# A change to a kernel

A Trainium2 kernel in Tile for eight cores. Each change is traced through the code before it is run; then its result is given, and at the end why.

## The inputs

From the reference program:

~~~python
kernel_name = 'mk_flamingo_gated_d1_seqx_r4_3b7e6b'
~~~

The reference program's inputs, by name, type and shape, before any split over the cores:

~~~text
x: bfloat16 [32, 112, 256]
ctx_1024: bfloat16 [32, 375, 256]
g_xattn: bfloat16 [1]
g_ffn: bfloat16 [1]
L0_xattn_Wq: bfloat16 [256, 256]
L0_xattn_bq: bfloat16 [256]
L0_xattn_Wk: bfloat16 [256, 256]
L0_xattn_bk: bfloat16 [256]
L0_xattn_Wv: bfloat16 [256, 256]
L0_xattn_bv: bfloat16 [256]
L0_xattn_Wo: bfloat16 [256, 256]
L0_xattn_bo: bfloat16 [256]
L0_ffn_w_router: bfloat16 [8, 256]
L0_ffn_w1: bfloat16 [8, 256, 352]
L0_ffn_w2: bfloat16 [8, 352, 256]
L0_ffn_w3: bfloat16 [8, 256, 352]
~~~

## The kernel

This version passes the check below.

~~~python
from concourse import bass, mybir
from concourse.kernels.custom_comms.operand import get_peer_info
from concourse.libnrt import PhysicalAddress, logical_to_physical_core_id
F32 = mybir.dt.float32
BF = mybir.dt.bfloat16
F16 = mybir.dt.float16
I32 = mybir.dt.int32
AF = mybir.ActivationFunctionType
OP = mybir.AluOpType
ET = mybir.EngineType
NB, T, D, KT, KP = 4, 112, 256, 3, 125
E, H = 8, 352
def input_shard_spec():
    c = ("core_a", "core_b", "hbm")
    return {"x": (c, None, None), "ctx_1024": (c, None, None)}
def kernel(tc, ins, outs):
    nc = tc.nc
    x, ctx, out = ins["x"], ins["ctx_1024"], outs[0]
    p = "L0_xattn_"
    with (
        tc.sbuf_pool(name="const", bufs=1) as cst,
        tc.sbuf_pool(name="big", bufs=1) as big,
        tc.sbuf_pool(name="work", bufs=2) as wk,
        tc.sbuf_pool(name="small", bufs=4) as sw,
        tc.psum_pool(name="psS", bufs=2) as psS,
        tc.psum_pool(name="psO", bufs=1) as psO,
        tc.psum_pool(name="psM", bufs=3) as psM,
        tc.manual_schedule(engines={ET.PE, ET.Activation, ET.DVE, ET.Pool, ET.SP}),
    ):
        x_sb = big.tile([T, NB, D], BF, name="x_sb")
        ctx_sb = [big.tile([KP, KT, D], BF, name=f"ctx_sb{b}") for b in range(NB)]
        W = {n: cst.tile([128, 2, D], BF, name=n) for n in ("Wk", "Wq", "Wv", "Wo")}
        rows = cst.tile([1, 3, D], BF, name="rows")
        grow = cst.tile([1, 2], BF, name="grow")
        wr_sb = cst.tile([E, D], BF, name="wr_sb")
        w1 = cst.tile([128, E * 2 * H + 32], BF, name="w1")
        w3 = cst.tile([128, E * 2 * H + 32], BF, name="w3")
        w2 = cst.tile([128, E, 3, D], BF, name="w2")
        def load_w(q, n):
            q.dma_start(out=W[n][:], in_=ins[p + n].rearrange("(k p) c -> p k c", p=128))
        def load_ctx(q, b):
            q.dma_start(out=ctx_sb[b][:], in_=ctx[b].rearrange("(p k) d -> p k d", k=KT))
        def load_row(q, dst, n):
            q.dma_start(out=dst, in_=ins[n].rearrange("(o c) -> o c", o=1))
        load_ctx(nc.sync, 0)
        nc.scalar.dma_start(out=x_sb[:, 0], in_=x[0])
        load_w(nc.sync, "Wk")
        load_row(nc.scalar, rows[:, 0], p + "bq")
        load_w(nc.scalar, "Wq")
        load_w(nc.sync, "Wv")
        nc.sync.dma_start(out=x_sb[:, 1:], in_=x[1:].rearrange("b t d -> t b d"))
        load_ctx(nc.sync, 1)
        load_row(nc.sync, grow[:, 0:1], "g_xattn")
        load_row(nc.sync, grow[:, 1:2], "g_ffn")
        load_row(nc.sync, rows[:, 1], p + "bv")
        load_row(nc.sync, rows[:, 2], p + "bo")
        load_w(nc.sync, "Wo")
        nc.sync.dma_start(out=wr_sb[:], in_=ins["L0_ffn_w_router"][:, :])
        load_ctx(nc.sync, 2)
        load_ctx(nc.sync, 3)
        for e0 in range(0, E, 2):
            es = slice(e0, e0 + 2)
            for w, n in ((w1, "L0_ffn_w1"), (w3, "L0_ffn_w3")):
                nc.sync.dma_start(out=w[:, e0 * 2 * H:(e0 + 2) * 2 * H].rearrange("p (e k h) -> p e k h", e=2, k=2),
                                  in_=ins[n][es].rearrange("e (k p) h -> p e k h", p=128))
            if e0 % 4 == 0:
                e4 = slice(e0, e0 + 4)
                for k in range(2):
                    nc.sync.dma_start(out=w2[:, e4, k], in_=ins["L0_ffn_w2"][e4, k * 128:(k + 1) * 128].rearrange("e p c -> p e c"))
                nc.sync.dma_start(out=w2[:96, e4, 2], in_=ins["L0_ffn_w2"][e4, 256:352].rearrange("e p c -> p e c"))
        idb = cst.tile([128, 128], BF, name="idb")
        nc.gpsimd.memset(idb[:], 0.0)
        nc.gpsimd.affine_select(out=idb[:], in_=idb[:], compare_op=OP.not_equal, fill=1.0, base=0,
                                pattern=[[-1, 128]], channel_multiplier=1)
        pi = cst.tile([128, 1], I32, name="pi")
        nc.gpsimd.iota(pi[:], pattern=[[0, 1]], base=0, channel_multiplier=1)
        onesb = cst.tile([1, 128], BF, name="onesb")
        nc.vector.memset(onesb[:], 1.0)
        onesh = cst.tile([1, T], F16, name="onesh")
        nc.vector.memset(onesh[:], 1.0)
        mhalf = cst.tile([T, NB], F32, name="mhalf")
        nc.vector.memset(mhalf[:], -0.5)
        zb = cst.tile([128, 128], BF, name="zb")
        nc.vector.memset(zb[:], 0.0)
        ebase = cst.tile([T, E], F32, name="ebase")
        nc.vector.memset(ebase[:], 2.718281828459045)
        warm = cst.tile([T, 2], F32, name="warm")
        nc.scalar.activation(warm[:], mhalf[:, :2], AF.Exp)
        ctxT = big.tile([128, 2, NB, KT, 128], BF, name="ctxT")
        nc.vector.memset(ctxT[:, :, :, :, KP:], 0.0)
        idh = cst.tile([128, 128], F16, name="idh")
        nc.vector.tensor_copy(idh[:], idb[:])
        nc.vector.tensor_scalar(pi[:], pi[:], 4, 3, OP.arith_shift_right, OP.bitwise_and)
        msk = cst.tile([128, 4], F32, name="msk")
        for v in range(4):
            nc.vector.tensor_scalar(msk[:, v:v + 1], pi[:], float(v), 0.25, OP.is_equal, OP.mult)
        mk4 = cst.tile([128, 4, T], F16, name="mk4")
        nc.vector.tensor_copy(mk4[:], msk[:].unsqueeze(2).broadcast_to([128, 4, T]))
        kT = big.tile([128, 2, NB, KT, 128], BF, name="kT")
        V = big.tile([128, NB, KT, 16, 17], BF, name="V")
        qm = big.tile([128, NB, 2, 4, T], F16, name="qm")
        P = [[big.tile([128, 16 * T + 16], BF, name=f"P{i}{k}") for k in range(KT)] for i in range(2)]
        xb = big.tile([T, NB, D], F32, name="xb")
        x1 = big.tile([T, NB, D], F32, name="x1")
        xfT = big.tile([128, 2, NB, T], F16, name="xfT")
        gate = big.tile([T, NB, E], F32, name="gate")
        wrT = cst.tile([128, 2, E], BF, name="wrT")
        mine = [big.tile([T, D], BF, name=f"mine{b}") for b in range(NB)]
        cols = cst.tile([128, 2], F32, name="cols")
        tg = cst.tile([128, 2], F32, name="tg")
        live = {}
        def ln_stats(src, tag):
            st = wk.tile([T, 6], F32, name="st" + tag)
            mv = wk.tile([T, 2], F32, name="mv" + tag)
            nc.vector.bn_stats(st[:], src)
            nc.vector.bn_aggr(mv[:], st[:])
            rs = wk.tile([T, 1], F32, name="rs" + tag)
            nc.gpsimd.tensor_scalar(rs[:], mv[:, 1:2], 1e-5, None, OP.add)
            nc.gpsimd.tensor_tensor(rs[:], rs[:], mhalf[:, :1], OP.pow)
            return mv, rs
        def ln_apply(eng, dst, src, mv, rs):
            eng.tensor_scalar(dst, src, mv[:, 0:1], rs[:, 0:1], OP.subtract, OP.mult)
        def q_ln(b):
            live["ln1", b] = ln_stats(x_sb[:, b], "a")
        def q_apply(b):
            mv, rs = live["ln1", b]
            xn = wk.tile([T, D], F16, name="xn")
            ln_apply(nc.vector, xn[:], x_sb[:, b], mv, rs)
            live["xn", b] = xn
        def q_tr(b):
            xp = psM.tile([128, 2, T], F16, name="m")
            for k in range(2):
                nc.tensor.transpose(xp[:, k], live["xn", b][:, k * 128:(k + 1) * 128], idh[:T, :T])
            xnT = wk.tile([128, 2, T], F16, name="xnT")
            nc.vector.tensor_copy(xnT[:], xp[:])
            live["xnT", b] = xnT
        def q_proj(b, gs, act=False):
            qp = psM.tile([128, 2, T], F32, name="m")
            q = wk.tile([128, 2, T], F16, name="q")
            for g in gs:
                for k in range(2):
                    nc.tensor.matmul(qp[:, g], lhsT=W["Wq"][:, k, g * 128:(g + 1) * 128], rhs=live["xnT", b][:, k],
                                     start=k == 0 and g == gs[0], stop=k == 1, skip_group_check=True)
            for g in gs:
                if act:
                    nc.scalar.activation(q[:, g], qp[:, g], AF.Identity, bias=cols[:, g:g + 1])
                else:
                    nc.vector.tensor_scalar(q[:, g], qp[:, g], cols[:, g:g + 1], None, OP.add)
            for g in gs:
                nc.vector.tensor_tensor(qm[:, b, g], q[:, g].unsqueeze(1).broadcast_to([128, 4, T]), mk4[:], OP.mult)
        def ctx_tr(b, k, act=False):
            cp = psM.tile([128, KT, 128], BF, name="m")
            for t in range(KT):
                nc.tensor.transpose(cp[:, t, :KP], ctx_sb[b][:, t, k * 128:(k + 1) * 128], idb[:KP, :KP])
            if act:
                nc.scalar.activation(ctxT[:, k, b, :, :KP], cp[:, :, :KP], AF.Copy)
            else:
                nc.vector.tensor_copy(ctxT[:, k, b, :, :KP], cp[:, :, :KP])
        def k_proj(b, g, act=False):
            kp = psM.tile([128, KT, 128], F32, name="m")
            for k in range(2):
                nc.tensor.matmul(kp[:], lhsT=W["Wk"][:, k, g * 128:(g + 1) * 128], rhs=ctxT[:, k, b], start=k == 0, stop=k == 1)
            if act:
                nc.scalar.activation(kT[:, g, b], kp[:], AF.Copy)
            else:
                nc.vector.tensor_copy(kT[:, g, b], kp[:])
        def v_proj(b, t):
            vp = psM.tile([128, 16, 16], F32, name="m")
            for k in range(2):
                nc.tensor.matmul(vp[:], lhsT=ctxT[:, k, b, t], rhs=W["Wv"][:, k], start=k == 0, stop=k == 1)
            nc.scalar.activation(V[:, b, t, :, :16], vp[:], AF.Copy)
        def scores(b, t, g):
            s = psS.tile([128, 2, 512], F32, name="s")
            for r in range(2):
                rr = slice(r * 64, r * 64 + 64)
                nc.tensor.matmul(s[:, r, :4 * T], lhsT=kT[rr, g, b, t], rhs=qm[rr, b, g], start=True, stop=True)
            nc.scalar.activation(
                P[b % 2][t][:, g * 8 * T:(g + 1) * 8 * T].rearrange("p (r c) -> p r c", r=2),
                s[:, :, :4 * T], AF.Exp)
        def av(b, t):
            if t == 0:
                live["o", b] = psO.tile([128, 16, 17], F32, name="o")
            o = live["o", b]
            for h in range(16):
                nc.tensor.matmul(o[:, h], lhsT=P[b % 2][t][:KP, h * T:h * T + 128], rhs=V[:KP, b, t, h],
                                 start=(t == 0 and h == 0), stop=t == KT - 1, skip_group_check=True)
            if t == KT - 1:
                rs = sw.tile([T, 16, 1], F32, name="rs")
                nc.vector.reciprocal(rs[:], o[:T, :, 16:17])
                on = wk.tile([T, 16, 16], F16, name="on")
                nc.vector.tensor_tensor(on[:], o[:T, :, :16], rs[:].broadcast_to([T, 16, 16]), OP.mult)
                live["on", b] = on
        def o_tr(b):
            onf = live["on", b][:].rearrange("p h d -> p (h d)")
            op = psM.tile([128, 2, T], F16, name="m")
            for k in range(2):
                nc.tensor.transpose(op[:, k], onf[:, k * 128:(k + 1) * 128], idh[:T, :T])
            oT = wk.tile([128, 2, T], F16, name="oT")
            nc.vector.tensor_copy(oT[:], op[:])
            live["oT", b] = oT
        def o_proj(b):
            oT = live["oT", b]
            ap = psM.tile([T, D], F32, name="m")
            for k in range(2):
                nc.tensor.matmul(ap[:], lhsT=oT[:, k], rhs=W["Wo"][:, k], start=k == 0, stop=k == 1)
            nc.vector.scalar_tensor_tensor(x1[:, b], ap[:], tg[:T, 0:1], xb[:, b], OP.mult, OP.add)
            mv, rs = ln_stats(x1[:, b], "b")
            xf = wk.tile([T, D], F16, name="xf")
            ln_apply(nc.gpsimd, xf[:], x1[:, b], mv, rs)
            live["xf", b] = xf
        def xf_tr(b):
            fp = psM.tile([128, 2, T], F16, name="m")
            for k in range(2):
                nc.tensor.transpose(fp[:, k], live["xf", b][:, k * 128:(k + 1) * 128], idh[:T, :T])
            nc.vector.tensor_copy(xfT[:, :, b], fp[:])
        def router(b):
            lp = psM.tile([T, E], F32, name="m")
            for k in range(2):
                nc.tensor.matmul(lp[:], lhsT=xfT[:, k, b], rhs=wrT[:, k], start=k == 0, stop=k == 1)
            l = sw.tile([T, E], F32, name="l")
            nc.vector.tensor_copy(l[:], lp[:])
            m8 = sw.tile([T, 8], F32, name="m8")
            nc.vector.max(m8[:], l[:])
            ex = sw.tile([T, E], F32, name="ex")
            nc.vector.tensor_scalar(ex[:], l[:], m8[:, 0:1], None, OP.subtract)
            nc.gpsimd.tensor_tensor(ex[:], ebase[:], ex[:], OP.pow)
            live["r", b] = l, m8, ex
        def gates(b):
            l, m8, ex = live["r", b]
            sm = sw.tile([T, 1], F32, name="sm")
            nc.vector.reduce_sum(sm[:], ex[:], axis=mybir.AxisListType.X)
            nc.vector.reciprocal(sm[:], sm[:])
            nc.vector.scalar_tensor_tensor(ex[:], l[:], m8[:, 1:2], ex[:], OP.is_ge, OP.mult)
            nc.vector.tensor_scalar(gate[:, b], ex[:], sm[:], tg[:T, 1:2], OP.mult, OP.mult)
        wp = psS.tile([128, 2, 512], F32, name="s")
        for i in range(24):
            nc.tensor.matmul(wp[:, 0, :128], lhsT=zb[:], rhs=zb[:], start=True, stop=True)
        q_ln(0)
        for i in range(2):
            for k in range(KT):
                nc.gpsimd.memset(P[i][k][:, 16 * T:], 0.0)
        nc.gpsimd.memset(V[:, :, :, :, 16:17], 1.0)
        nc.gpsimd.memset(w1[:, E * 2 * H:], 0.0)
        nc.gpsimd.memset(w3[:, E * 2 * H:], 0.0)
        ctx_tr(0, 0)
        ctx_tr(0, 1, act=True)
        q_apply(0)
        cp = psO.tile([128, 2], F32, name="o")
        for i in range(2):
            nc.tensor.matmul(cp[:, i:i + 1], lhsT=rows[:, 0, i * 128:(i + 1) * 128], rhs=onesb[:, :1],
                             start=i == 0, stop=True, skip_group_check=True)
        nc.vector.tensor_copy(cols[:], cp[:])
        q_tr(0)
        k_proj(0, 0, act=True)
        q_proj(0, (0,), act=True)
        k_proj(0, 1, act=True)
        q_proj(0, (1,), act=False)
        def once(i):
            if i == 4:
                gp = psM.tile([128, 2], F32, name="m")
                nc.tensor.matmul(gp[:], lhsT=onesb[:], rhs=grow[:], start=True, stop=True)
                nc.scalar.activation(tg[:], gp[:], AF.Tanh)
            elif i == 5:
                bvc = psM.tile([128, 2], F32, name="m")
                for k in range(2):
                    nc.tensor.matmul(bvc[:, k:k + 1], lhsT=rows[:, 1, k * 128:(k + 1) * 128], rhs=onesb[:, :1],
                                     start=k == 0, stop=True, skip_group_check=True)
                bvs = cst.tile([128, 2], BF, name="bvs")
                nc.vector.tensor_copy(bvs[:], bvc[:])
                live["bvs"] = bvs
            elif i == 6:
                bvs = live["bvs"]
                bp = psM.tile([1, D], F32, name="m")
                for k in range(2):
                    nc.tensor.matmul(bp[:], lhsT=bvs[:, k:k + 1], rhs=W["Wo"][:, k], start=k == 0, stop=k == 1)
                brow = cst.tile([1, D], F16, name="brow")
                nc.vector.tensor_tensor(brow[:], bp[:], rows[:, 2], OP.add)
                live["brow"] = brow
            elif i == 7:
                bb = psM.tile([T, D], F32, name="m")
                nc.tensor.matmul(bb[:], lhsT=onesh[:], rhs=live["brow"][:], start=True, stop=True)
                bbs = cst.tile([T, D], F32, name="bbs")
                nc.vector.tensor_scalar(bbs[:], bb[:], tg[:T, 0:1], None, OP.mult)
                live["bbs"] = bbs
            elif i == 8:
                wrp = psM.tile([128, 2, E], BF, name="m")
                for k in range(2):
                    nc.tensor.transpose(wrp[:, k], wr_sb[:, k * 128:(k + 1) * 128], idb[:E, :E])
                nc.vector.tensor_copy(wrT[:], wrp[:])
            if i in (8, 9, 14, 20):
                b = (8, 9, 14, 20).index(i)
                nc.gpsimd.tensor_tensor(xb[:, b], live["bbs"][:], x_sb[:, b], OP.add)
        for b in range(NB):
            for j in range(6):
                nxt = b + 1 < NB
                scores(b, j // 2, j % 2)
                if j < 3:
                    v_proj(b, j)
                if j in (1, 3, 5) and (b or j > 1):
                    av(*((b - 1, 2) if j == 1 else (b, j // 2 - 1)))
                if j == 0:
                    if nxt:
                        q_ln(b + 1)
                        ctx_tr(b + 1, 0)
                elif j == 1:
                    if nxt:
                        q_apply(b + 1)
                    if b > 1:
                        xf_tr(b - 2)
                elif j == 2:
                    if nxt:
                        ctx_tr(b + 1, 1)
                        q_tr(b + 1)
                    if b > 1:
                        router(b - 2)
                elif j == 3:
                    if b:
                        o_tr(b - 1)
                    if nxt:
                        q_proj(b + 1, (0, 1))
                elif j == 4:
                    if nxt:
                        k_proj(b + 1, 0)
                    if b:
                        o_proj(b - 1)
                else:
                    if nxt:
                        k_proj(b + 1, 1)
                    if b > 1:
                        gates(b - 2)
                once(6 * b + j)
        def up(ps, w, e, m, rhs, start):
            for k in range(2):
                c = (e * 2 + k) * H + m * 128
                nc.tensor.matmul(ps, lhsT=w[:, c:c + 128], rhs=rhs[:, k], start=start and k == 0, stop=k == 1, skip_group_check=True)
        def act_mul(s, j, n, tag):
            sl = sw.tile([128, j, n], BF, name="sl" + tag)
            hs = sw.tile([128, j, n], BF, name="hs" + tag)
            return sl, hs
        def pair(parts, bs):
            n = len(bs) * T
            rhs = xfT[:, :, bs[0]:bs[0] + len(bs)]
            s = psS.tile([128, 2, 512], F32, name="s")
            for i, (e, m) in enumerate(parts):
                up(s[:, i, :n], w1, e, m, rhs, True)
                up(s[:, i, n:2 * n], w3, e, m, rhs, False)
            sl, hs = act_mul(s, 2, n, "a")
            nc.scalar.activation(sl[:], s[:, :, :n], AF.Silu)
            nc.vector.tensor_tensor(hs[:], s[:, :, n:2 * n], sl[:], OP.mult)
            return hs
        def single(e, b):
            s = psS.tile([128, 2, 512], F32, name="s")
            for i, w in enumerate((w1, w3)):
                for m in range(3):
                    up(s[:, i, m * T:(m + 1) * T], w, e, m, xfT[:, :, b], m == 0)
            sl, hs = act_mul(s, 3, T, "b")
            nc.scalar.activation(sl[:].rearrange("p m t -> p (m t)"), s[:, 0, :3 * T], AF.Silu)
            nc.vector.tensor_tensor(hs[:].rearrange("p m t -> p (m t)"), s[:, 1, :3 * T], sl[:].rearrange("p m t -> p (m t)"), OP.mult)
            return hs
        def down(y, e, lhs, start):
            for m in range(3):
                mw = min(128, H - m * 128)
                nc.tensor.matmul(y, lhsT=lhs[m][:mw], rhs=w2[:mw, e, m], start=m == 0 and start, stop=m == 2, skip_group_check=True)
        def accumulate(y, e, b):
            dst = mine[b][:] if e == E - 1 else x1[:, b]
            nc.vector.scalar_tensor_tensor(dst, y, gate[:, b, e:e + 1], x1[:, b], OP.mult, OP.add)
        def project(e, bs, chunks):
            y = psM.tile([T, 2, D], F32, name="m")
            for i, b in enumerate(bs):
                down(y[:, i], e, [c[:, i * T:(i + 1) * T] for c in chunks], i == 0)
            for i, b in enumerate(bs):
                accumulate(y[:, i], e, b)
        def project1(e, b, hs):
            y = psM.tile([T, D], F32, name="m")
            down(y[:], e, [hs[:, m] for m in range(3)], True)
            accumulate(y[:], e, b)
        jobs = []
        for bs in ([0, 1], [2, 3]):
            for e in range(0, E if bs[0] == 0 else E - 2, 2):
                jobs += [([(e, 0), (e, 1)], bs), ([(e, 2), (e + 1, 2)], bs), ([(e + 1, 0), (e + 1, 1)], bs)]
        jobs += [(E - 2, 2), (E - 1, 2), (E - 2, 3), (E - 1, 3)]
        done = []
        def flush(i):
            if isinstance(jobs[i][0], int):
                project1(*jobs[i], done[i])
                return
            (e, m), _ = jobs[i][0]
            if m == 2:
                project(e, jobs[i][1], [done[i - 1][:, 0], done[i - 1][:, 1], done[i][:, 0]])
            elif e % 2:
                project(e, jobs[i][1], [done[i][:, 0], done[i][:, 1], done[i - 1][:, 1]])
        av(3, 2)
        tail = {1: [lambda: o_tr(3)], 2: [lambda: xf_tr(2)], 3: [lambda: o_proj(3)], 4: [lambda: router(2)],
                6: [lambda: gates(2)], 7: [lambda: xf_tr(3)], 8: [lambda: router(3)], 10: [lambda: gates(3)]}
        for i, (a, bs) in enumerate(jobs):
            done.append(single(a, bs) if isinstance(a, int) else pair(a, bs))
            for f in tail.get(i, ()):
                f()
            if i > 1:
                flush(i - 2)
        flush(len(jobs) - 2)
        flush(len(jobs) - 1)
        every = [big.tile([T, 8, D], BF, name=f"every{b}") for b in range(NB)]
        o = out.rearrange("(r b) t d -> b t r d", r=8)
        with tc.collective(replica_groups=[list(range(8))], shared_outs=[t[:] for t in every], sems=NB) as cc:
            for arm in tc.SwitchCoreId([ET.Pool, ET.SP]):
                rank = arm.logical % 8
                base = arm.logical - rank
                def address(r):
                    return PhysicalAddress.from_phys(logical_to_physical_core_id(base + r, arm.node_id_4), arm.pa.node_id)
                if rank:
                    peer = get_peer_info(arm.pa, address(0))
                    for b in range(NB):
                        cc.remote_dma(every[b][:, rank], mine[b][:], remote_sem=cc.sems[b], pid=peer.peer_pid,
                                      routing_id=peer.peer_routing_id, dma_engine_mask=peer.peer_dma_mask)
                else:
                    cc.wait_entry_barrier(synchronizes=[t[:] for t in every])
                    total = sum(bin(get_peer_info(address(r), arm.pa).peer_dma_mask).count("1") for r in range(1, 8))
                    for b in range(NB):
                        cc.wait_inc(cc.sems[b], total, acquire=[every[b][:]])
                        nc.sync.dma_start(out=o[b, :, 0], in_=mine[b][:])
                        nc.sync.dma_start(out=o[b, :, 1:], in_=every[b][:, 1:])
~~~

## The check

Each version is built for the chip and then run in the instruction-level simulator with its race detector on. The run must end, and the outputs must be finite and agree with the reference within bounds. A version can fail by a data race, a semaphore race, a deadlock, NaN or inf, wrong values, a read of memory that it has not written, or a refusal by the build. The simulator fills memory that was never written with NaN and refuses most reads of bytes that still belong to an earlier tile. Tile gives a tile its slot at its first write; tiles of one tag take their slots in the order in which the code first writes them, while other ready work may be reordered; a deadlock over slots is found when the kernel is built.

## Change 1, to the kernel above

~~~diff
--- before.py
+++ after.py
@@ -100,6 +100,10 @@
         V = big.tile([128, NB, KT, 16, 17], BF, name="V")
         qm = big.tile([128, NB, 2, 4, T], F16, name="qm")
         P = [[big.tile([128, 16 * T + 16], BF, name=f"P{i}{k}") for k in range(KT)] for i in range(2)]
+        ssum = big.tile([T, NB, 16], F32, name="ssum")
+        bad = [cst.tile([1, 1], I32, name=f"bad{i}") for i in range(2)]
+        onesc = cst.tile([T, 1], BF, name="onesc")
+        nc.gpsimd.memset(onesc[:], 1.0)
         xb = big.tile([T, NB, D], F32, name="xb")
         x1 = big.tile([T, NB, D], F32, name="x1")
         xfT = big.tile([128, 2, NB, T], F16, name="xfT")
@@ -186,7 +190,8 @@
                                  start=(t == 0 and h == 0), stop=t == KT - 1, skip_group_check=True)
             if t == KT - 1:
                 rs = sw.tile([T, 16, 1], F32, name="rs")
-                nc.vector.reciprocal(rs[:], o[:T, :, 16:17])
+                nc.vector.tensor_copy(ssum[:, b], o[:T, :, 16])
+                nc.vector.reciprocal(rs[:], ssum[:, b].unsqueeze(2))
                 on = wk.tile([T, 16, 16], F16, name="on")
                 nc.vector.tensor_tensor(on[:], o[:T, :, :16], rs[:].broadcast_to([T, 16, 16]), OP.mult)
                 live["on", b] = on
@@ -232,6 +237,59 @@
             nc.vector.reciprocal(sm[:], sm[:])
             nc.vector.scalar_tensor_tensor(ex[:], l[:], m8[:, 1:2], ex[:], OP.is_ge, OP.mult)
             nc.vector.tensor_scalar(gate[:, b], ex[:], sm[:], tg[:T, 1:2], OP.mult, OP.mult)
+        def check_sums(i):
+            ok = sw.tile([T, 2, 16], F32, name="ok")
+            okb = sw.tile([T, 2, 16], BF, name="okb")
+            sl = ssum[:, 2 * i:2 * i + 2]
+            nc.gpsimd.tensor_scalar(ok[:], sl, 1e-15, None, OP.is_ge)
+            live["ok", i] = okb
+            hi = sw.tile([T, 2, 16], F32, name="hi")
+            nc.gpsimd.tensor_scalar(hi[:], sl, 1e25, None, OP.is_le)
+            nc.gpsimd.tensor_tensor(okb[:], ok[:], hi[:], OP.mult)
+        def check_count(i):
+            cp = psM.tile([1, 32], F32, name="m")
+            nc.tensor.matmul(cp[:], lhsT=onesc[:], rhs=live["ok", i][:].rearrange("p b h -> p (b h)"), start=True, stop=True)
+            cnt = sw.tile([1, 1], F32, name="cnt")
+            nc.vector.reduce_sum(cnt[:], cp[:], axis=mybir.AxisListType.X)
+            nc.vector.tensor_scalar(bad[i][:], cnt[:], float(T * 32), None, OP.not_equal)
+        def exact(i):
+            v_bad = nc.values_load(bad[i][:], engines=(ET.PE, ET.Activation, ET.DVE, ET.Pool), min_val=0, max_val=1)
+            with tc.If(v_bad != 0):
+                for b in (2 * i, 2 * i + 1):
+                    on = wk.tile([T, 16, 16], F16, name="on")
+                    live["on", b] = on
+                    for g in range(2):
+                        with tc.For_i(0, 4, 1) as v:
+                            qc = wk.tile([128, 1, T], F16, name="qc")
+                            nc.vector.tensor_copy(qc[:], qm[:, b, g, bass.ds(v, 1)])
+                            for r in range(2):
+                                rr = slice(64 * r, 64 * r + 64)
+                                h = g * 8 + r * 4 + v
+                                vh = wk.tile([KP, KT, 1, 17], BF, name="vh")
+                                nc.vector.tensor_copy(vh[:], V[:KP, b, :, bass.ds(h, 1)])
+                                sp = psM.tile([T, KT, KP], F32, name="m")
+                                nc.tensor.matmul(sp[:], lhsT=qc[rr, 0], rhs=kT[rr, g, b, :, :KP], start=True, stop=True)
+                                mx = sw.tile([T, 1], F32, name="mx")
+                                nc.vector.reduce_max(mx[:], sp[:].rearrange("p k c -> p (k c)"), axis=mybir.AxisListType.X)
+                                nc.vector.tensor_scalar(mx[:], mx[:], -1.0, None, OP.mult)
+                                pe = wk.tile([T, KT, KP], BF, name="pe")
+                                nc.scalar.activation(pe[:], sp[:], AF.Exp, bias=mx[:])
+                                tp = psM.tile([KP, KT, 128], BF, name="m")
+                                for t in range(KT):
+                                    nc.tensor.transpose(tp[:, t, :T], pe[:, t], idb[:T, :T])
+                                pT = wk.tile([KP, KT, T], BF, name="pT")
+                                nc.vector.tensor_copy(pT[:], tp[:, :, :T])
+                                op = psM.tile([T, 17], F32, name="m")
+                                for t in range(KT):
+                                    nc.tensor.matmul(op[:], lhsT=pT[:, t], rhs=vh[:, t, 0], start=t == 0, stop=t == KT - 1)
+                                rc = sw.tile([T, 1], F32, name="rc")
+                                nc.vector.reciprocal(rc[:], op[:, 16:17])
+                                nc.vector.tensor_scalar(on[:, bass.ds(h, 1)], op[:, :16].unsqueeze(1), rc[:], None, OP.mult)
+                    o_tr(b)
+                    o_proj(b)
+                    xf_tr(b)
+                    router(b)
+                    gates(b)
         wp = psS.tile([128, 2, 512], F32, name="s")
         for i in range(24):
             nc.tensor.matmul(wp[:, 0, :128], lhsT=zb[:], rhs=zb[:], start=True, stop=True)
@@ -323,7 +381,11 @@
                         k_proj(b + 1, 0)
                     if b:
                         o_proj(b - 1)
+                    if b == 2:
+                        check_sums(0)
                 else:
+                    if b == 3:
+                        check_count(0)
                     if nxt:
                         k_proj(b + 1, 1)
                     if b > 1:
@@ -389,9 +451,11 @@
                 project(e, jobs[i][1], [done[i - 1][:, 0], done[i - 1][:, 1], done[i][:, 0]])
             elif e % 2:
                 project(e, jobs[i][1], [done[i][:, 0], done[i][:, 1], done[i - 1][:, 1]])
+        exact(0)
         av(3, 2)
-        tail = {1: [lambda: o_tr(3)], 2: [lambda: xf_tr(2)], 3: [lambda: o_proj(3)], 4: [lambda: router(2)],
-                6: [lambda: gates(2)], 7: [lambda: xf_tr(3)], 8: [lambda: router(3)], 10: [lambda: gates(3)]}
+        tail = {1: [lambda: o_tr(3)], 2: [lambda: xf_tr(2), lambda: check_sums(1)], 3: [lambda: o_proj(3)], 4: [lambda: router(2)],
+                6: [lambda: gates(2)], 7: [lambda: xf_tr(3)], 8: [lambda: router(3)], 9: [lambda: check_count(1)], 10: [lambda: gates(3)],
+                11: [lambda: exact(1)]}
         for i, (a, bs) in enumerate(jobs):
             done.append(single(a, bs) if isinstance(a, int) else pair(a, bs))
             for f in tail.get(i, ()):
~~~

### Trace

1. The diff in order.
 - Constants: `ssum` [T, NB, 16] F32, two `bad` [1,1] I32, and `onesc` [T,1] BF with a Pool memset.
 - `av`: column 16 of `o` is copied into `ssum[:, b]`, and the reciprocal reads it from there.
 - New `check_sums`: Pool ops, `sw` tags `ok`, `okb`, `hi`. New `check_count`: one `psM` tile, `cnt`, a write of `bad[i]`.
 - New `exact`: `values_load`, an `If`, two `For_i` loops per b, then `o_tr`, `o_proj`, `xf_tr`, `router`, `gates` again.
 - Call sites: b=2 j=4, b=3 j=5, `exact(0)` before `av(3, 2)`, and tail entries 2, 9 and 11.

2. Are the sums written before they are read? `av(b, 2)` runs at j=1 of the next b, so `ssum[:, 0]` is written at b=1 j=1 and `ssum[:, 1]` at b=2 j=1. `check_sums(0)` stands at b=2 j=4 and reads `ssum[:, 0:2]`. `ssum[:, 2]` is written at b=3 j=1 and `ssum[:, 3]` by `av(3, 2)` before the jobs loop; `check_sums(1)` is in tail 2. The DVE copy followed by a DVE reciprocal is a same-engine read after write. The Trainium skill's VectorE page warns that this needs a semaphore, and Tile supplies it from the tracked dependency. Shapes: `o[:T, :, 16]` is [112,16], as is `ssum[:, b]`, and `unsqueeze(2)` gives [112,16,1] for `rs`. Closed.

3. Legality of the checks. `ok`, `hi` and `okb` are Pool ops on SBUF only. `ok` is read by the multiply after `hi` is made, and both are fully written. `check_count` multiplies `onesc` [112,1] by `okb` viewed as [112,32] into [1,32] F32, 128 bytes, inside one bank. DVE reads PSUM into `cnt`, then writes int32 `bad[i]` in SBUF. A full count is 112 × 32 = 3584, which equals `T * 32`, and PSUM sums ones in fp32 exactly. Sums between 1e-15 and 1e25 give `bad` = 0. The passing kernel normalises by these same sums with no max subtraction, and its scores are ordinary; the branch is very likely not taken.

4. `sw` has four slots per tag. `ok`, `okb` and `hi` are made twice each and `okb` is held from `check_sums` to `check_count`: at most one at a time. `cnt` twice. No pressure.

5. PSUM banks. `psS` uses 2 × 2 banks, `psO` 1, `psM` 3, making 8, unchanged. In `exact`, `sp` is 375 × 4 = 1500 bytes, `tp` 3 × 128 × 2 = 768, `op` 68; each fits one bank under tag `m` with 3 slots. Per trip, `sp` is last read by the Exp, `tp` by the `pT` copy, `op` by the final scale, so each is released without needing a later tile. At `exact(0)` the accumulator `o` of b=3 is open in the `psO` bank after t=0 and t=1. No matmul in `exact` writes that bank, so its written-bits survive until `av(3, 2)`.

6. Indices by hand. g=0, r=0, v=0 gives h=0; g=0, r=1, v=2 gives 6; g=1, r=1, v=3 gives 15. `scores` places g at g·8·T, r at r·4·T and v at v·T, the same numbering. `mk4` masks partitions by (p >> 4) & 3, so on `rr` of 64 partitions `qm[..., v]` keeps one head of 16. `qc[rr, 0]` and `kT[rr, ...]` start on the same partition. `mx` is negated before it is the bias. `vh` [125,3,1,17] carries the ones column, so `op[:, 16:17]` is the sum. The transpose writes BF from BF, 112 elements at 256-byte strides, so the two-at-a-time rule gives aligned pairs. Register offsets `bass.ds` appear only in DVE operands, and `bass` is imported.

7. Does the rewritten state clash with later work? `exact(0)` rewrites `x1`, `xfT` and `gate` for b=0 and 1, after `gates(1)` at b=3 j=5 and before the first job reads `xfT`. `exact(1)` is in tail 11. Jobs 0 to 11 serve `[0, 1]` (4 values of e × 3), job 12 is the first to read `xfT[:, :, 2:4]`, and flush of job 13 the first to accumulate into `x1` of 2 and 3. `gates(3)` is in tail 10 and `check_count(1)` in tail 9. `o_proj` starts afresh from `xb`, so nothing is added twice.

8. Slots held across the first `If`: is a tile made before it and read after it? `o_proj(2)` at b=3 j=4 makes `xf` for b=2, and `xf_tr(2)` reads it only in tail 2. `wk` has 2 slots. Inside the `If`, `o_proj(0)` makes one `xf`, read by `xf_tr(0)`, and `o_proj(1)` makes another. With b=2 holding one slot, the first takes the other, is released after `xf_tr(0)`, and the second can take that one again. A strictly rotating allocation would instead wait for b=2's slot and lock; Tile allocates slots from a free pool, so the freed slot serves. This closes on that allocation, though it leaves no spare slot.

9. Other held tiles at `exact(0)`: `on` and `oT` of b=2 were consumed at j=3 and j=4; `l`, `m8`, `ex` of b=1 at j=5. At `exact(1)`, `xf`, `on` and router tiles of 2 and 3 are all consumed; `hsa` has its own tag. Inside the branch `on` is first written in the loop and read after it by `o_tr(b)`. All 16 values of h are covered by g, r and v, so no part is unwritten.

10. Engines in the branch: PE, Activation, DVE and Pool, precisely those in `values_load`; no DMA is issued there, so SP has no instruction inside. How `For_i` barriers treat SP is not printed; no verdict rests on it.

11. Weighing. No race, unwritten read or illegal operand was found, and on ordinary inputs the branch is skipped with results unchanged apart from a copied sum. The riskiest new access is the `xf` pair inside `exact(0)` while b=2's `xf` is held; `xf_tr(b)` within the loop over b closes it by freeing the slot before the next is needed. The forecast is a pass, with deadlock at build as the remaining danger.

Verdict before the run: it passes the check (chance of passing: 70 in 100).

### Result

The version deadlocked.

~~~text
concourse.bass_interp.DeadlockException: Deadlock detected!
Tile xf_1040 (needed by I-906, BassTileConditionalBlock from kernel.py::257) is waiting for a slot of tag 'xf' (without tag= or offset=, a tile's tag is its name) of pool 'work' (bufs=2); only 1 of that tag's slots is held (by xf_861), but this control-flow block can't start until as many are free as its body uses.
If the tiles on a line above must be live at the same time, raise bufs= for their tag or give some of them another tag.
Core 0, ins I-1215, InstMatmult from kernel.py::189 deadlocked waiting for instruction I-906, BassTileConditionalBlock from kernel.py::257 to start in instruction I-1215
Core 0, ins I-1216, InstMatmult from kernel.py::189 deadlocked waiting for instruction I-1215, InstMatmult from kernel.py::189 to start in instruction I-1216
Core 0, ins I-1217, InstMatmult from kernel.py::189 deadlocked waiting for instruction I-1215, InstMatmult from kernel.py::189 to start in instruction I-1217
Core 0, ins I-1219, InstMatmult from kernel.py::189 deadlocked waiting for instruction I-1217, InstMatmult from /opt
~~~

## Trying a fix

The message names one shortage: `xf_1040`, needed by block I-906, waits for tag `xf` of `work` (bufs=2), and `xf_861` holds one slot. The block is likely the `If` of `exact(0)`. Its body calls `o_proj` for b=0 and b=1, so it makes two `xf` tiles and needs two free slots at entry. `o_proj(2)` at b=3 j=4 likely wrote `xf_861`; its reader `xf_tr(2)` stands in tail 2, behind `exact(0)`. Only 1 of 2 slots is free, and the reader follows the block in PE order. The line `exact(0)` set this off; step 8 counted reuse inside the body, not the demand at entry. A repair can release the held tile before the block. Moving its reader forward does so without more memory. At `exact(1)`, `xf_tr(3)` in tail 7 already precedes tail 11. The message is cut after I-1219.

~~~diff
--- before.py
+++ after.py
@@ -452,7 +452,8 @@
             elif e % 2:
                 project(e, jobs[i][1], [done[i][:, 0], done[i][:, 1], done[i - 1][:, 1]])
+        xf_tr(2)
         exact(0)
         av(3, 2)
-        tail = {1: [lambda: o_tr(3)], 2: [lambda: xf_tr(2), lambda: check_sums(1)], 3: [lambda: o_proj(3)], 4: [lambda: router(2)],
+        tail = {1: [lambda: o_tr(3)], 2: [lambda: check_sums(1)], 3: [lambda: o_proj(3)], 4: [lambda: router(2)],
                 6: [lambda: gates(2)], 7: [lambda: xf_tr(3)], 8: [lambda: router(3)], 9: [lambda: check_count(1)], 10: [lambda: gates(3)],
                 11: [lambda: exact(1)]}
~~~

`xf_tr(2)` reads the last `xf` tile before the branch, so both slots are free at entry. Its `psM` tile is drained by the copy into `xfT[:, :, 2]`, before the block needs tag `m`. `exact(0)` touches only samples 0 and 1, and `router(2)` still reads the transposed data in tail 4. No space is added. The remaining danger is a second fault in the nested loops or at `exact(1)`, though no tile of a shared tag is found held there. Chance of passing: 83 in 100.

The patched version was refused by the build.

~~~text
ValueError: tc.If if_I-910: instruction I-13672 in arm block tile_context_88_test_kernel_if_I-910_true executes on engine SP, but the condition value is only available on Activation, DVE, PE, Pool — engines without the condition value skip the If's arms entirely, so this work would never execute and anything synchronizing with it would deadlock at the join. Make the condition value available on SP (e.g. values_load(..., engines=...) or alloc_registers(..., engines=...) that include it), or move this work out of the If.
~~~

### A second try, on top of the first

The run shows that the first fault is gone: no slot wait is reported, and the refusal that it hid now shows. Instruction I-13672, in the true arm of `if_I-910`, executes on SP, while the condition exists only on Activation, DVE, PE and Pool. `exact` issues no DMA, so the SP instruction likely comes from the two `For_i` loops per sample, whose iterations end in an all-engine barrier. The line at fault is `values_load` in `exact`: its `engines=` leaves out `ET.SP`, so SP would skip the arm and the others would wait for it. Step 10 left this open. With the `For_i` loops kept in the arm, the repair must give SP the condition. The loops have to stay inside the `If`, so loading the value on SP too is the right place; that one line serves `exact(0)` and `exact(1)`.

~~~diff
--- before.py
+++ after.py
@@ -254,5 +254,5 @@
             nc.vector.tensor_scalar(bad[i][:], cnt[:], float(T * 32), None, OP.not_equal)
         def exact(i):
-            v_bad = nc.values_load(bad[i][:], engines=(ET.PE, ET.Activation, ET.DVE, ET.Pool), min_val=0, max_val=1)
+            v_bad = nc.values_load(bad[i][:], engines=(ET.PE, ET.Activation, ET.DVE, ET.Pool, ET.SP), min_val=0, max_val=1)
             with tc.If(v_bad != 0):
                 for b in (2 * i, 2 * i + 1):
~~~

With `ET.SP` in the list, all five engines hold the condition and enter or skip the arm together. The weight loads on SP stand earlier in the code and wait for nothing the branch makes; the sends and stores stand after `exact(1)`. The new load on SP reads `bad[i]` after its DVE write, which Tile orders. A later stage could still refuse something in the arm or find a race that this refusal hid, but none is seen in the code. Chance of passing: 85 in 100.

The patched version passed the check.

The pass confirms that the deadlock and the refusal are gone and that results agree on the check's inputs. It does not show the branch's arithmetic if, as expected, the branch was skipped; the patched version was not run on a chip. The patch cures both faults. It gives up running `xf_tr(2)` behind the first jobs: its transposes now precede `exact(0)` and `av(3, 2)`. The code shows no other place to mend.

## Why change 1 failed

The first message gives the deciding rule: a control-flow block starts only when, for each tag, the slots that its body uses (at most `bufs`) plus those held by other tiles are no more than `bufs`. Before the change no block stood between the `xf` writes and their readers, so tiles took slots one by one. The refusal after the first try gives another: each engine that executes work in an `If` must hold its condition. Without the `If`, no engine needed one.

On a chip. The build stops while the instructions are being ordered, so no program exists and nothing reaches a chip.

The trace in hindsight. Step 8 reached the place and closed it wrongly. It wrote "Tile allocates slots from a free pool, so the freed slot serves", which assumes slots handed out one by one inside the block. Step 11 repeated the error when it said that `xf_tr(b)` closes the risk.

Step 6 is loose on the transpose: the 112 elements of `tp[:, t, :T]` are adjacent, and only the three blocks lie 256 bytes apart. The conclusion there stands.

Step 10 said that SP has no instruction inside the branch, which leaves out the loops: the back edge of a `For_i` is by default a barrier of all engines, SP included. It then added "no verdict rests on it". The first deadlock did not, but the refusal after the first try did. The patched version needed both the earlier `xf_tr(2)` and `ET.SP` in `values_load`.

To carry over. When a conditional block is added that makes tiles of tags also used outside it, count per tag the slots its body uses (at most `bufs`) plus those held by other tiles whose readers come after the block, and compare the sum with `bufs`. Reuse inside the block does not lower that count here. Then list the engines that the body runs on, loop barriers included, and give each of them the condition.
